# A change to a kernel

A Trainium2 kernel in Tile. Each change is traced through the code before it is run; then its result is given, and at the end why.

## The inputs

From the reference program:

~~~python
kernel_name = 'mk_gnn_resnorm_d2_gnn_r8_e5a633'
~~~

The reference program's inputs, by name, type and shape:

~~~text
x: float32 [6250, 256]
src: int32 [100000]
dst: int32 [100000]
L0_gnn_weight: float32 [512, 256]
L0_gnn_bias: float32 [256]
L1_gnn_W_gc: float32 [256, 256]
L1_gnn_b_gc: float32 [256]
L1_gnn_W_res: float32 [256, 256]
L1_gnn_b_res: float32 [256]
L1_gnn_Wg: float32 [256, 64]
L1_gnn_bg: float32 [64]
L1_gnn_w1: float32 [64, 256, 512]
L1_gnn_b1: float32 [64, 512]
L1_gnn_w2: float32 [64, 512, 256]
L1_gnn_b2: float32 [64, 256]
L1_gnn_gamma: float32 [256]
L1_gnn_beta: float32 [256]
~~~

## The kernel

This version passes the check below. Parts that the changes do not touch are left out, as marked.

~~~python
from contextlib import ExitStack
import concourse.bass as bass
import concourse.tile as tile
from concourse import mybir
from concourse.bass import ds
from concourse.masks import make_identity
from concourse._compat import with_exitstack
F32 = mybir.dt.float32
F16 = mybir.dt.float16
BF16 = mybir.dt.bfloat16
I32 = mybir.dt.int32
AF = mybir.ActivationFunctionType
OP = mybir.AluOpType
AX = mybir.AxisListType
PSUM = bass.MemoryType.PSUM
DRAM = bass.MemoryType.DRAM
P = 128
N = 6250
D = 256
E = 100000
# ... lines 21 to 24 left out
NT = (N + P - 1) // P
NCH = (E + P - 1) // P
ETAIL = E - (NCH - 1) * P
NPAD = NT * P
ACH, DCH = 200, 264
DENSE, EDGE, MORE = 448, 384, 368
ND = (EDGE + MORE + P - 1) // P
# ... lines 32 to 41 left out
OHB = 4
RBUF = (4, 6)
SECOND = {"x1": 2, "pT": 1, "t2": 2, "pB": 1, "pC": 1}
DX = D + NEXP
LAYER = {"xw": 3, "xb": 3, "po": 2, "o": 5, "rv": 2, "h3": 2}
# ... lines 47 to 50 left out
def edge_groups(c0, c1, width, most):
    groups = []
    while c0 < c1:
        g = 1
        while g < min(most, c1 - c0):
            e0, e1 = c0 * P, (c0 + g + 1) * P
            per = E * E / (2.0 * N * e1)
            if N * (e1 / E) ** 2 - N * (e0 / E) ** 2 + 1 + 5 * (e1 - e0) ** 0.5 / per > width:
                break
            g += 1
        groups.append((c0, g))
        c0 += g
# ... lines 63 to 69 stand in the diff
        e = c0 * P
        low.append(N * (e / E) ** 2 - 2.0 * N * e / E ** 2 * 5 * (e * (1 - e / E)) ** 0.5)
    last = []
    for t in range(NT):
        j = len(GGRP) - 1
        while j > 0 and low[j] >= (t + 1) * P:
            j -= 1
        last.append(j)
    need = [max([0] + [(t + 1) * P for t in range(NT) if last[t] < j]) for j in range(len(GGRP))]
    return last, need
TLAST, GNEED = tile_groups()
# ... lines 81 to 89 stand in the diff
            due = sorted((q for q in self.queue if q[0] <= self.now), key=lambda q: q[:2])
            if not due:
                return
            self.queue.remove(due[0])
            due[0][2]()
    def drain(self):
        while self.queue:
            self.advance()
class Track:
    def __init__(self, items, begin, end):
        self.items, self.n, self.done, self.begin, self.end = iter(items), len(items), 0, begin, end
    def at(self, step):
        due = self.n if step >= self.end else self.n * max(0, step + 1 - self.begin) // (self.end - self.begin)
        while self.done < due:
# ... lines 104 to 128 left out
):
    nc = tc.nc
    def inclusive_sums(pool, start, n, tag):
        cur, step = start, 1
        while step < n:
# ... lines 134 to 138 left out
    def ceil_div_p(pool, res, v, shape, tag):
        i = pool.tile(shape, I32, name=f"{tag}_i")
        nc.vector.tensor_scalar(i, v, float(P - 1), None, op0=OP.add)
# ... lines 142 to 164 left out
    gp = gpctx.enter_context(tc.tile_pool(name="gp", bufs=1, side="right"))
    acc = gp.tile([P, 2, NACC], F32, name="acc")
    deg = gp.tile([P, NT], F32, name="deg")
# ... lines 168 to 172 left out
    with ExitStack() as gctx:
# ... lines 174 to 180 left out
        ep1 = ep1ctx.enter_context(tc.tile_pool(name="ep1", bufs=1))
# ... lines 182 to 211 left out
        nothing = ep1.tile([P, 512], F32, name="nothing")
# ... lines 213 to 221 left out
        with tc.tile_pool(name="pl", bufs=1) as pl, tc.tile_pool(name="pps", bufs=1, space=PSUM) as pps:
# ... lines 223 to 241 left out
            first = pl.tile([P, NCH], F32, name="first")
            nc.vector.tensor_copy(first.rearrange("p (k c) -> p k c", k=2), pfirst[:, :, :half])
            base = pl.tile([P, NCH], F32, name="base")
            late = pl.tile([P, DCH], F32, name="late")
            groups = [(c0, c0, g) for c0, g in DGRP] + [(c0, c0, g) for c0, g in GGRP]
            runs = []
            for i, (c0, col, g) in enumerate(groups):
                if runs and runs[-1][3] == g and i not in (len(DGRP), 0):
                    runs[-1][4] += 1
                else:
                    runs.append([i, c0, col, g, 1])
            gbase = pl.tile([P, ng], F32, name="gbase")
            of_gathered = [r for r in runs if r[0] >= len(DGRP)]
            of_counted = [r for r in runs if r[0] < len(DGRP)]
# ... lines 256 to 265 left out
            nc.vector.tensor_sub(rel[:, DCH:], dst_f[:, DCH:], base[:, DCH:])
# ... lines 267 to 269 left out
            wins = slice(len(DGRP), ng)
            nc.vector.tensor_copy(base_i[:, wins], gbase[0:1, wins])
            nc.vector.tensor_scalar(wdst[:, wins], gbase[:, wins], iota_p, None, op0=OP.add)
# ... lines 273 to 276 left out
            nc.vector.memset(near[:, NG:], OUTSIDE)
            nc.vector.tensor_copy(near[:, :NG], rel[:, DCH:])
# ... lines 279 to 281 left out
            least = pl.tile([P, len(DGRP)], F32, name="least")
            for k, (a, b, lo_, hi_) in enumerate(((0, len(AGRP), 0, DENSE), (len(AGRP), len(DGRP), EDGE, EDGE + MORE))):
                v = least[:, a:b]
                nc.vector.tensor_scalar(v, gbase[:, a:b], float(-lo_), 0.0, op0=OP.add, op1=OP.max)
                nc.vector.tensor_scalar_min(v, v, float(hi_ - lo_ - DWIN))
                nc.vector.tensor_copy(base_i[:, a:b], least[0:1, a:b])
                nc.vector.scalar_tensor_tensor(v, v, float(lo_), gbase[:, a:b], op0=OP.add, op1=OP.not_equal)
            nc.vector.tensor_reduce(bad[:, 2:3], least, AX.X, OP.max)
            nc.vector.tensor_tensor(late, dst_f[:, :DCH], first[:, 1 : DCH + 1], op=OP.is_gt)
            nc.vector.tensor_reduce(bad[:, 3:4], late, AX.X, OP.max)
            nc.vector.tensor_sub(rel[:, :DCH], dst_f[:, :DCH], base[:, :DCH])
            out_w = pl.tile([P, NCH], F32, name="out_w")
            nc.vector.tensor_scalar(out_w[:, :DCH], rel[:, :DCH], float(DWIN), None, op0=OP.is_ge)
            nc.vector.tensor_scalar(out_w[:, DCH:], rel[:, DCH:], float(P), None, op0=OP.is_ge)
            nc.vector.scalar_tensor_tensor(out_w, rel, 0.0, out_w, op0=OP.is_lt, op1=OP.add)
            real = pl.tile([P, 1], F32, name="real")
            nc.vector.tensor_scalar(real, iota_p, float(ETAIL), None, op0=OP.is_lt)
            nc.vector.tensor_mul(out_w[:, NCH - 1 :], out_w[:, NCH - 1 :], real)
            nc.vector.tensor_reduce(bad[:, 0:1], out_w, AX.X, OP.max)
            nc.vector.tensor_tensor(need, gbase[:, len(DGRP) :], need, op=OP.is_lt)
            nc.vector.tensor_reduce(bad[:, 1:2], need, AX.X, OP.max)
            nc.vector.tensor_reduce(doubt, bad, AX.X, OP.max)
            hi_i = pl.tile([P, NCH], I32, name="hi_i")
            nc.vector.tensor_single_scalar(hi_i, src_i, 7, op=OP.arith_shift_right)
            nc.vector.memset(hi[:, NCH:], OUTSIDE)
            nc.vector.memset(lo[:, NCH:], 0.0)
            nc.vector.tensor_copy(hi[:, :NCH], hi_i)
            lo_i = pl.tile([P, NCH], I32, name="lo_i")
            nc.vector.tensor_single_scalar(lo_i, src_i, P - 1, op=OP.bitwise_and)
            nc.vector.tensor_copy(lo[:, :NCH], lo_i)
            nc.vector.scalar_tensor_tensor(rel[:, :DCH], hi_i[:, :DCH], float(DWIN), rel[:, :DCH],
                                           op0=OP.mult, op1=OP.add)
            nc.vector.tensor_scalar(real, real, -OUTSIDE, OUTSIDE, op0=OP.mult, op1=OP.add)
            nc.vector.tensor_add(hi[:, NCH - 1 : NCH], hi[:, NCH - 1 : NCH], real)
        cv = core.rearrange("(p r) d -> p r d", p=P)
        fills = [cv[:, r0 : r0 + 14, :] for r0 in range(0, 2 * NT, 14)]
        ordered = {mybir.EngineType.PE, mybir.EngineType.DVE, mybir.EngineType.Activation, mybir.EngineType.SP}
        trips = []
# ... lines 320 to 326 stand in the diff
                if turned is not None:
                    turned()
            def add():
# ... lines 330 to 337 stand in the diff
            return oh
        def dense_product(steps, psd, parts, side, windows):
            pd = {(h, w): psd.tile([P, b - a], F32, name=f"pd{h}{w}") for h in range(2) for w, (_, a, b, _) in enumerate(windows)}
            nxt = []
            def one(t, half):
                while half == 0 and len(nxt) < 3 and t + len(nxt) < NT:
                    nxt.append(parts(t + len(nxt)))
# ... lines 345 to 352 left out
            def add():
# ... lines 354 to 357 left out
            return [lambda t=t, k=k: one(t, k) for t in range(NT) for k in range(2)] + [lambda: steps.after(1, add)]
# ... lines 359 to 362 left out
        def any_order(table, counts):
            with ExitStack() as c:
                wk = c.enter_context(tc.tile_pool(name="wkx", bufs=2))
                ps = c.enter_context(tc.tile_pool(name="psx", bufs=2, space=PSUM))
                with tc.For_i(0, trips[0], 1) as ch:
# ... lines 368 to 385 left out
                    for w0_ in range(0, NPAD, P):
                        tw = wk.tile([P, 1], F32, name="tw")
                        nc.vector.tensor_scalar(tw, to, float(-w0_), None, op0=OP.add)
                        oh = wk.tile([P, P], F32, name="ohx")
                        nc.vector.tensor_scalar(oh, iota_row, tw, None, op0=OP.is_equal)
                        px = ps.tile([P, 2, P], F32, name="px")
# ... lines 392 to 395 left out
                        if counts:
                            pc = ps.tile([P, NT], F32, name="pc")
                            nc.tensor.matmul(pc[:, 0:1], oh, ones[:, 0:1], start=True, stop=True)
                            a = deg[:, w0_ // P : w0_ // P + 1]
                            nc.vector.tensor_add(a, a, pc[:, 0:1])
        xtv = x_t.rearrange("(k p) n -> p k n", p=P)
        x3v = x3_rows.rearrange("n s c -> n (s c)")
        h3v = h3_rows.rearrange("n h s c -> n (h s c)")
        def held(free, name):
# ... lines 405 to 411 stand in the diff
            yield 2
            yield from held(free, "xb")
# ... lines 414 to 419 stand in the diff
                nc.tensor.matmul(po, agg(k), w0[:, 2 + k, :], start=(k == 0), stop=(k == 1))
            yield 2
            if used is not None:
                used()
            yield from held(free, "o")
            o = wk.tile([P, D], F32, name="o", bufs=LAYER["o"])
            nc.vector.scalar_tensor_tensor(o, po, rdeg, xw, op0=OP.mult, op1=OP.add)
            free["xw"] += 1
            free["po"] += 1
# ... lines 429 to 436 left out
            nc.vector.reciprocal(ss, ss)
            nc.vector.scalar_tensor_tensor(o, o, ss, xb, op0=OP.mult, op1=OP.add)
            free["xb"] += 1
# ... lines 440 to 446 left out
            nc.vector.reciprocal(sd, sd)
# ... lines 448 to 450 left out
            nc.sync.dma_start(x1_rows[row, :], o)
            yield from held(free, "h3")
# ... lines 453 to 455 left out
            nc.scalar.activation(part[0], ov, AF.Copy, scale=rsq_out)
            yield 2
            yield from held(free, "rv")
            rv = wk.tile([P, 2, P], F32, name="rv", bufs=LAYER["rv"])
            nc.vector.scalar_tensor_tensor(rv, ov, rsq_out, part[0], op0=OP.mult, op1=OP.subtract)
            free["o"] += 1
            yield 1
            nc.scalar.copy(part[1], rv)
            yield 1
            nc.vector.tensor_sub(part[2], rv, part[1])
            free["rv"] += 1
            yield 1
            nc.sync.dma_start(h3v[row, :], h3.rearrange("p h s c -> p (h s c)"))
            free["h3"] += 1
        def staged(steps, gen):
            def go():
                wait = next(gen, None)
                if wait is not None:
                    steps.after(wait, go)
            go()
        with ExitStack() as c:
            wk = c.enter_context(tc.tile_pool(name="wkg", bufs=2))
            ps1 = c.enter_context(tc.tile_pool(name="ps1", bufs=1, space=PSUM))
            ps2 = c.enter_context(tc.tile_pool(name="ps2", bufs=2, space=PSUM))
            nbuf, xgrp = 9, 0
            while GGRP[xgrp][0] - DCH < FIRST:
                xgrp += 1
            xch = GGRP[xgrp][0]
            bufs = []
            rsq_out = wk.tile([P, NT], F32, name="rsq_out", bufs=1)
            rdegs = wk.tile([P, NT], F32, name="rdegs", bufs=1)
            ohp = None
            steps = Steps()
            complete = [-1]
            free = dict(LAYER)
            def edge_rows(pool, ch, dt):
                oh = pool.tile([P, P], dt, name="oh")
                r = rel[:, ch : ch + 1]
                if dt == F32 and ch % 2 and ch - DCH > 12:
                    nc.vector.tensor_scalar(oh, iota_row, r, None, op0=OP.is_equal)
                else:
                    nc.scalar.activation(oh, iota_row, AF.Abs, bias=r, scale=-1.0)
                    nc.scalar.activation(oh, oh, AF.Relu, bias=ones[:, 0:1], scale=-1.0)
# ... lines 499 to 504 stand in the diff
                    ohw = wk.tile([P, P], F32, name="ohw", bufs=2)
                    nc.vector.tensor_scalar(ohw, iota_row, wlo[:, j : j + 1], None, op0=OP.is_equal)
# ... lines 507 to 517 stand in the diff
                def more_rows(ch):
                    if ch >= NCH:
                        return
                    i = ch - DCH
                    if ch < xch:
                        ready.append(edge_rows(ohf, ch, F32))
                    else:
                        if i % OHB == 0 or near_now[0] is None:
                            near_now[0] = near4(ohp, i - i % OHB)
                        ready.append(near_now[0][:, :, i % OHB])
                near_now = [None]
                with tc.tile_pool(name="stf", bufs=1, side="right") as stf, \
                        tc.tile_pool(name="ohf", bufs=6, side="right") as ohf:
# ... lines 531 to 533 left out
                    for i in range(ahead):
                        more_rows(DCH + i)
                    for g_, (c0, g) in enumerate(GGRP[:xgrp]):
                        po = ps2.tile([P, D + 1], F32, name="po")
                        for ch in range(c0, c0 + g):
# ... lines 539 to 542 left out
                            nc.tensor.matmul(po, ready.pop(0), r, start=(ch == c0), stop=(ch == c0 + g - 1))
                            if ch == c0 + g - 1:
                                group_end(g_, po)
                            yield ch - DCH
                for i in range(ahead):
                    more_rows(xch + i)
                for g_, (c0, g) in enumerate(GGRP):
                    if g_ < xgrp:
                        continue
                    po = ps2.tile([P, D + 1], F32, name="po")
                    for ch in range(c0, c0 + g):
# ... lines 554 to 556 left out
                        oh = ready.pop(0)
                        for s in (2, 0, 1) if ch == c0 else (0, 1, 2):
                            w = D + (s == 2)
                            nc.tensor.matmul(po[:, :w], oh, r[:, s * D : s * D + w], start=(ch == c0 and s == 2),
                                             stop=(ch == c0 + g - 1 and s == 2))
                        if ch == c0 + g - 1:
                            group_end(g_, po)
                        yield ch - DCH
            def three(wx, t0):
# ... lines 566 to 572 left out
                nc.scalar.copy(x3[:, :n, 0, :], v)
# ... lines 574 to 576 left out
                nc.scalar.copy(x3[:, :n, 1, :], v)
# ... lines 578 to 581 left out
            def own(wx, psx, t):
                row = slice(t * P, (t + 1) * P)
                tt = wx.tile([P, 2, P], F32, name="tt")
                nc.sync.dma_start(tt, xtv[:, :, row])
                yield 4
                po = psx.tile([P, D], F32, name="px")
                for k in range(2):
                    nc.tensor.matmul(po, tt[:, k, :], w0[:, k, :], start=(k == 0), stop=(k == 1))
                yield 2
                xw = wx.tile([P, D], F32, name="xwo")
                nc.scalar.copy(xw, po)
                yield 2
                nc.sync.dma_start(xw_rows[row, :], xw)
# ... lines 595 to 608 left out
            def counts(ohc, psa):
                where = {}
                for j, (c0, g) in enumerate(DGRP):
# ... lines 612 to 614 left out
                def prepare(ch):
                    if ch >= DCH:
# ... lines 617 to 622 left out
                def add(j, pa):
# ... lines 624 to 628 left out
                    nc.scalar.copy(adj[:, :, ds(b + 1, DWIN - 1)], pa[:, :, 1:])
                def one(ch):
                    for k in range(0, 3) if ch == 0 else (2,):
                        prepare(ch + k)
                    j, first, last = where[ch]
# ... lines 634 to 636 left out
                    nc.tensor.matmul(pa[0].rearrange("p t w -> p (t w)"), low, places.pop(ch), start=first, stop=last)
                    by_source(low, high)
                    if last:
                        steps.after(2, lambda pa=pa[0]: add(j, pa))
                return [lambda ch=ch: one(ch) for ch in range(DCH)]
            def sources():
                made = {}
                def prepare(c0):
                    if c0 < NCH:
# ... lines 646 to 650 left out
                def one(c0):
                    for k in (0, 1) if c0 == DCH else (1,):
                        prepare(c0 + k * OHB)
                    ohs, ohh = made.pop(c0)
                    for k in range(min(OHB, NCH - c0)):
                        by_source(ohs[:, :, k], ohh[:, :, k])
                return [lambda c0=c0: one(c0) for c0 in range(DCH, NCH, OHB)]
            def by_destination(psg):
# ... lines 659 to 666 left out
                def add():
                    for w, (_, _, n, t) in enumerate(pieces):
                        a = deg[:n, t : t + 1]
                        nc.vector.tensor_add(a, a, pg[:n, w : w + 1])
                return [lambda w=w, t0=t0: some(w, t0, min(t0 + 7, NT)) for w in range(len(pieces))
                        for t0 in range(0, NT, 7)] + [lambda: steps.after(2, add)]
            def out_degrees(ph, psf):
# ... lines 674 to 680 left out
                nc.vector.tensor_scalar_min(doubt, pf, 1.0)
                for k, n in enumerate((NCH, NT)):
                    nc.vector.tensor_scalar(extra[:, k : k + 1], doubt[0:1, :], float(n), None, op0=OP.mult)
                nc.vector.tensor_scalar(sound, doubt, -1.0, 1.0, op0=OP.mult, op1=OP.add)
                nc.vector.tensor_scalar_max(rsq_out, hist, 1.0)
                nc.scalar.activation(rsq_out, rsq_out, AF.Sqrt)
# ... lines 687 to 698 stand in the diff
                cx, ca, cb, hold, cd, cg = (ExitStack() for _ in range(6))
                wx3 = cx.enter_context(tc.tile_pool(name="wx3", bufs=7))
                rows_of_g = gathered()
                next(rows_of_g)
                tracks = [Track([lambda t0=t0: staged(steps, three(wx3, t0)) for t0 in range(0, NT, 2)], 0, X_END)]
                size = 420
                tracks.append(Track([lambda v=v, a=a: nc.vector.memset(v[:, a : min(a + size, v.shape[1])], 0.0)
                                     for v, a0 in ((flat_a, by_pool), (flat_b, 0))
                                     for a in range(a0, v.shape[1], size)], 2, X_END + 4))
                due, wl, psl = 0.0, None, None
                psa, todo, dense_done = [None], list(range(ND, NT)) + list(range(ND)), 0
                def dense(end, adj, n, to):
# ... lines 711 to 716 left out
                    return Track(dense_product(steps, psd, parts, lambda x3, s, h: x3[:, s, h * P : (h + 1) * P],
                                               [(adj, 0, n, to)]), steps.now + 1, end)
                def work(i):
                    nonlocal due, wl, psl, ohp, dense_done
                    if i == X_END + 9:
                        cx.close()
                        st = c1.enter_context(tc.tile_pool(name="st", bufs=1))
                        for k in range(nbuf):
                            bufs.append(st.tile([P, 3 * D + 1], BF16, name=f"rows3{k}"))
# ... lines 726 to 730 left out
                        psx = ca.enter_context(tc.tile_pool(name="psx1", bufs=1, space=PSUM))
                        psa[0] = ca.enter_context(tc.tile_pool(name="psa", bufs=3, space=PSUM))
                        wx = ca.enter_context(tc.tile_pool(name="wx", bufs=3))
                        every = counts(ohc, psa)
                        tracks.append(Track(every[:ACH], i, A_END - 4))
                        tracks.append(Track(every[ACH:], A_END + 1, END - 4))
                        tracks.append(Track([lambda t=t: staged(steps, own(wx, psx, t)) for t in range(NT)],
                                            i + 4, A_END - 12))
                        tracks.append(Track(sources(), i + 8, END - 4))
                    if i == A_END:
                        ca.close()
                        psa[0] = cb.enter_context(tc.tile_pool(name="psb", bufs=2, space=PSUM))
                        tracks.append(dense(DA_END, adj_a, DENSE, 0))
                    if i == END:
                        cb.close()
                        with tc.tile_pool(name="psf", bufs=1, space=PSUM) as psf:
                            out_degrees(ph[0], psf)
                        hold.close()
                        wl = c1.enter_context(tc.tile_pool(name="wl", bufs=2))
                        psl = c1.enter_context(tc.tile_pool(name="psl", bufs=1, space=PSUM))
                        psg = cg.enter_context(tc.tile_pool(name="psg", bufs=1, space=PSUM))
                        tracks.append(Track(by_destination(psg), END + 4, DA_END))
                    for v in tracks:
                        v.at(i)
                    if i == DA_END + 3:
                        dense_done = DENSE // P
                        cd.close()
                        cg.close()
                        tracks.append(dense(DB_END, adj_b, MORE, EDGE))
                    if i == DB_END + 3:
                        dense_done = ND
# ... lines 762 to 771 stand in the diff
                while True:
                    work(i)
                    if i == END + 40:
                        for k, n in enumerate((NCH, NT)):
                            trips.append(nc.values_load(extra[0:1, k : k + 1], min_val=0, max_val=n))
                    if i < NG - 1:
                        next(rows_of_g)
                    elif not todo and not steps.queue:
# ... lines 780 to 785 left out
        nc.vector.tensor_scalar(deg, deg, sound, None, op0=OP.mult)
        any_order(x, True)
        nc.vector.tensor_scalar_max(rsq_in, deg, 1.0)
        nc.scalar.activation(rsq_in, rsq_in, AF.Sqrt)
        nc.vector.reciprocal(rsq_in, rsq_in)
        with ExitStack() as c:
            wk = c.enter_context(tc.tile_pool(name="wkr", bufs=1))
            ps = c.enter_context(tc.tile_pool(name="psr", bufs=1, space=PSUM))
            with tc.For_i(0, trips[1], 1) as t:
                agg = wk.tile([P, 2, P], F32, name="agg")
                nc.vector.tensor_copy(agg, acc[:, :, ds(t * P, P)])
                a = acc[:, :, ds(t * P, P)]
                nc.vector.tensor_sub(a, agg, agg)
                rdeg = wk.tile([P, 2], F32, name="rdeg")
                nc.vector.tensor_copy(rdeg[:, 0:1], deg[:, ds(t, 1)])
                nc.vector.tensor_copy(rdeg[:, 1:2], hist[:, ds(t, 1)])
                nc.vector.tensor_scalar_max(rdeg, rdeg, 1.0)
                nc.scalar.activation(rdeg[:, 1:2], rdeg[:, 1:2], AF.Sqrt)
                nc.vector.reciprocal(rdeg, rdeg)
                for _ in layer1(wk, ps, ds(t * P, P), lambda k: agg[:, k, :], rdeg[:, 0:1], rdeg[:, 1:2], dict(LAYER)):
                    pass
        ep1ctx.close()
        rt = gctx.enter_context(tc.tile_pool(name="rt", bufs=1))
# ... lines 809 to 818 left out
        for n, w in (("wres", L1_gnn_W_res), ("wgc", L1_gnn_W_gc)):
            wt = rt.tile([P, 2, DX], F32, name=n)
            nc.scalar.dma_start(wt[:, :, :D], w.rearrange("(k p) n -> p k n", p=P))
            wide.append(wt)
# ... lines 823 to 827 left out
        def widen(wk, ps):
            for w in wide:
                for k in range(2):
                    pn = ps.tile([P, 2, P], F32, name="pT")
# ... lines 832 to 835 left out
                    nc.scalar.copy(wt, pn)
                    yield 1
                    pc = ps.tile([P, NEXP], F32, name="pC")
# ... lines 839 to 841 left out
                    nc.scalar.copy(w[:, k, D:], pc)
# ... lines 843 to 849 left out
            pc = ps.tile([P, NEXP], F32, name="pC")
# ... lines 851 to 865 left out
        nc.vector.tensor_scalar(enum, iota_row[:, :NEXP], float(-NEXP), None, op0=OP.add)
# ... lines 867 to 873 left out
        tile_no = rt.tile([P, NT], F32, name="tile_no")
        nc.gpsimd.iota(tile_no, pattern=[[1, NT]], base=0, channel_multiplier=0,
                       allow_small_or_imprecise_dtypes=True)
        live = rt.tile([P, NT], F32, name="live")
        nc.vector.memset(live, 1.0)
        nc.vector.tensor_scalar(live[:, NT - 1 :], iota_p, float(rows(NT - 1)), None, op0=OP.is_lt)
        twice = rt.tile([P, 2], F32, name="twice")
        for s in range(2):
            nc.vector.tensor_scalar(twice[:, s : s + 1], iota_p, 2.0, float(s + 1), op0=OP.mult, op1=OP.add)
        def mixed(*lists):
            lists = [list(v) for v in lists]
            while any(lists):
# ... lines 886 to 892 stand in the diff
            nc.sync.dma_start(x1, x1_rows[row, :])
            yield 4
            yield from held(free, "pT")
            pn = ps.tile([P, 2, P], F32, name="pT")
            for k in range(2):
                nc.tensor.transpose(pn[:, k, :], x1[:, k * P : (k + 1) * P], ident)
            free["x1"] += 1
            yield 2
            yield from held(free, "t2")
            t2 = wk.tile([P, 2, P], F32, name="t2", bufs=SECOND["t2"])
            nc.scalar.copy(t2, pn)
            free["pT"] += 1
            yield 2
            yield from held(free, "pB")
            pr = pq.tile([P, DX], F32, name="pR")
# ... lines 908 to 913 stand in the diff
            free["t2"] += 1
            yield 2
            xl = wk.tile([P, DX], F32, name="xl")
            nc.scalar.activation(xl, pg, AF.Copy, scale=rsq)
            yield 1
            lg = xl[:, D:]
            sel = wk.tile([P, 2, NEXP], BF16, name="sel", bufs=3)
            at = wk.tile([P, 2], F32, name="at", bufs=3)
# ... lines 922 to 925 left out
            for s in range(2):
                first += [
                    lambda s=s: vec.tensor_reduce(top_t(s), lg, AX.X, OP.max),
                    lambda s=s: vec.scalar_tensor_tensor(tmp, lg, top_t(s), enum, op0=OP.is_equal, op1=OP.mult),
                    lambda s=s: vec.tensor_reduce(at[:, s : s + 1], tmp, AX.X, OP.min),
                    lambda s=s: vec.tensor_scalar(sel[:, s, :], enum, at[:, s : s + 1], None, op0=OP.is_equal)]
                if s == 0:
                    first.append(lambda: vec.scalar_tensor_tensor(lg, sel[:, 0, :], -1e30, lg, op0=OP.mult, op1=OP.add))
            if last is not None:
                first += [lambda s=s: vec.tensor_scalar(sel[:, s, :], sel[:, s, :], last, None, op0=OP.mult)
                          for s in range(2)]
            first += [lambda: vec.tensor_add(both, sel[:, 0, :], sel[:, 1, :]),
                      lambda: vec.tensor_scalar(place, at, float(CAP), float(NEXP * CAP + P), op0=OP.mult, op1=OP.add)]
            if last is not None:
                first.append(lambda: vec.tensor_scalar(place, place, last, None, op0=OP.mult))
            mixed(first, *([waiting.pop(0)] if waiting else []))
            free["pB"] += 1
            nc.sync.dma_start(xx_tok[row, :], xl[:, :D])
            yield 5
            yield from held(free, "pC")
            pc = ps.tile([P, NEXP], F32, name="pC")
# ... lines 947 to 950 left out
            slot = wk.tile([P, 2], F32, name="slot")
# ... lines 952 to 956 left out
            second = [
                lambda: vec.tensor_tensor(rank, sel, pc[:, None, :].to_broadcast([P, 2, NEXP]), op=OP.mult),
                lambda: vec.tensor_add(sofar, sofar, both),
                lambda: vec.tensor_reduce(slot, rank, AX.X, OP.add),
# ... lines 961 to 969 left out
            waiting.append(second)
            for _ in range(10 if last is None else 0):
                if second in waiting:
                    yield 1
            if second in waiting:
                waiting.remove(second)
                mixed(second)
            free["pC"] += 1
            yield 4
            rs = wk.tile([P, 2, 2, P], BF16, name="rs", bufs=3)
            for s in range(2):
                nc.scalar.activation(rs[:, s, 0, :], rw[:, s, :], AF.Copy, scale=twice[:, s : s + 1])
                nc.scalar.activation(rs[:, s, 1, :], rw[:, s, :], AF.Copy, scale=number)
            yield 3
            to_table([(rs[:, s, :, :], blk[:, s, :]) for s in range(2)])
        with ExitStack() as c:
            st = c.enter_context(tc.tile_pool(name="st2", bufs=1))
            ohg = c.enter_context(tc.tile_pool(name="ohg2", bufs=4))
# ... lines 988 to 990 left out
            nbuf, ng2 = 12, NCH - DCH
            bufs = [st.tile([P, 2, 3, P], BF16, name=f"rows3{i}") for i in range(nbuf)]
            steps = Steps()
            complete = [-1]
            free = dict(SECOND)
            def gathered3():
                ready = [near4(ohg, 0), near4(ohg, OHB)]
                for g_, (c0, g) in enumerate(GGRP):
                    po = both_po[:, g_ % 2, :, :]
                    for ch in range(c0, c0 + g):
                        i = ch - DCH
                        r = bufs[ch % nbuf]
                        gather_rows(r.rearrange("p h s c -> p (h s c)"), h3v, src_i[:, ch : ch + 1])
                        if i % OHB == 0 and i + 2 * OHB < ng2:
                            ready.append(near4(ohg, i + 2 * OHB))
                        oh = ready[0][:, :, i % OHB]
                        if i % OHB == OHB - 1:
                            ready.pop(0)
                        for s in range(3):
                            nc.tensor.matmul(po, oh, r[:, :, s, :], start=(ch == c0 and s == 0),
# ... lines 1011 to 1020 stand in the diff
                nc.sync.dma_start(x3, h3_rows[t * P : (t + 1) * P])
                return x3
            D2_END = 116
            T_GAP = (ng2 - D2_END - 12) / NT
            with tc.manual_schedule(engines=ordered), ExitStack() as c2:
                cd = ExitStack()
                psd = cd.enter_context(tc.tile_pool(name="psd2", bufs=1, space=PSUM))
                dense = Track(dense_product(steps, psd, parts3, lambda x3, s, h: x3[:, h, s, :],
                                            [(adj_a, 0, DENSE, 0), (adj_b, 0, MORE, EDGE)]), 2, D2_END)
                staged(steps, widen(wk, ps1))
                made, waiting, pw = [], [], []
                def to_table(pairs):
                    for rw, blk in pairs:
                        for i in range(2):
                            nc.tensor.matmul(pw[i], rw[:, i, :], blk, start=not made, stop=(len(made) == 2 * NT - 1))
                        made.append(rw)
                rows_of_g = gathered3()
                i, t, due = 0, 0, 0.0
                while i < ng2 or len(made) < 2 * NT or steps.queue:
                    if i < ng2:
                        next(rows_of_g)
                    dense.at(i)
                    if i == D2_END + 3:
                        cd.close()
# ... lines 1045 to 1059 stand in the diff
                        nc.sync.dma_start(v, zero[:, None, :].to_broadcast([P, v.shape[1], D]))
                    i += 1
                for _ in rows_of_g:
                    pass
                assert not fills
                for k in range(2):
# ... lines 1066 to 1069 left out
        with ExitStack() as c:
            wk = c.enter_context(tc.tile_pool(name="wkr2", bufs=1))
            ps = c.enter_context(tc.tile_pool(name="psr2", bufs=1, space=PSUM))
            with tc.For_i(0, trips[1], 1) as t:
                agg = wk.tile([P, 2, P], F32, name="agg")
                nc.vector.tensor_copy(agg, acc[:, :, ds(t * P, P)])
                col = wk.tile([P, 4], F32, name="col")
                for k, v in enumerate((rsq_in, live, tile_no)):
                    nc.vector.tensor_copy(col[:, k : k + 1], v[:, ds(t, 1)])
                best = wk.tile([P, 2], F32, name="best")
                def add_table(pairs):
                    pw = [ps.tile([P, NBLK], F32, name=f"pw{i}") for i in range(2)]
# ... lines 1082 to 1086 left out
                for _ in layer2(wk, ps, ps, ds(t * P, P), lambda k: agg[:, k, :], col[:, 0:1], lambda s: best[:, s : s + 1],
# ... lines 1088 to 1095 left out
    give = route.tile([P, NBLK + 2], I32, name="give")
# ... lines 1097 to 1100 left out
    with ExitStack() as c:
        rp = c.enter_context(tc.tile_pool(name="rp", bufs=1))
        wk = c.enter_context(tc.tile_pool(name="wkr", bufs=3))
        ps = c.enter_context(tc.tile_pool(name="psr", bufs=1, space=PSUM))
# ... lines 1105 to 1109 left out
        nc.vector.tensor_scalar(gate1, ex, 1.0, None, op0=OP.add)
        nc.vector.reciprocal(gate1, gate1)
# ... lines 1112 to 1114 left out
        ptot = ps.tile([P, NEXP], F32, name="ptot")
# ... lines 1116 to 1125 left out
        nc.vector.scalar_tensor_tensor(units[:, 1, :], units[:, 0, :], -2.0, nblk, op0=OP.mult, op1=OP.add)
# ... lines 1127 to 1131 left out
        for k in range(2):
            nc.vector.scalar_tensor_tensor(place[:, k, :], iota_row[:, :NEXP], float(BPE), place[:, k, :],
                                           op0=OP.mult, op1=OP.add)
        for k, done in enumerate((WSTATIC, NSTATIC)):
            nc.vector.tensor_scalar(more[:, k : k + 1], upto[k][0:1, NEXP - 1 : NEXP], float(-done), 0.0,
                                    op0=OP.add, op1=OP.max)
# ... lines 1138 to 1208 left out
    def unit(k, wk, ps, w1t, w2t, b2b, ix, xb, bias):
        nh = 2 - k
        pt = ps.tile([P, 2, 2, P], F32, name="pt")
# ... lines 1212 to 1241 left out
        for h in range(nh):
            po = ps.tile([P, D], F32, name="po")
# ... lines 1244 to 1252 left out
    with ExitStack() as c:
        wp = c.enter_context(tc.tile_pool(name="wp", bufs=4))
        gk = c.enter_context(tc.tile_pool(name="gkm", bufs=1))
        wk = c.enter_context(tc.tile_pool(name="wkm", bufs=3))
        ps = c.enter_context(tc.tile_pool(name="psm", bufs=2, space=PSUM))
# ... lines 1258 to 1293 left out
    with ExitStack() as c:
        fp = c.enter_context(tc.tile_pool(name="fp", bufs=1))
        wk = c.enter_context(tc.tile_pool(name="wkf", bufs=6))
# ... lines 1297 to 1317 left out
        with tc.manual_schedule(engines=ordered):
            with tc.tile_pool(name="pacc", bufs=1, space=PSUM) as pacc, tc.tile_pool(name="pd", bufs=3, space=PSUM) as pd:
# ... lines 1320 to 1363 left out
            with tc.tile_pool(name="pz", bufs=8, space=PSUM) as pz:
# ... lines 1365 to 1405 left out
                np_, lag, ahead = len(pairs), 2, 6
# ... lines 1407 to 1428 left out
def kernel(**inputs):
# ... lines 1430 to 1442 left out
    for name, v in laid:
        a = _np.ascontiguousarray(v)
        arrays[f"in_{name}_dram"] = a
        args.append(nc.dram_tensor(f"in_{name}_dram", a.shape, _mybir.dt.from_np(a.dtype), kind="ExternalInput").ap())
    for i, (shape, dtype) in enumerate(_OUTS):
        dt = _mybir.dt.from_np(_np.dtype(dtype))
        args.append(nc.dram_tensor(f"out_{i}_dram", shape, dt, kind="ExternalOutput").ap())
# ... lines 1450 to 1454 left out
~~~

## The check

Each version is built for the chip and then run in the instruction-level simulator with its race detector on. The run must end, and the outputs must be finite and agree with the reference within bounds. A version can fail by a data race, a semaphore race, a deadlock, NaN or inf, wrong values, a read of memory that it has not written, or a refusal by the build. The simulator fills memory that was never written with NaN and refuses most reads of bytes that still belong to an earlier tile. Tile gives a tile its slot at its first write; tiles of one tag take their slots in the order in which the code first writes them, while other ready work may be reordered; a deadlock over slots is found when the kernel is built. The race detector takes semaphore waits and drains, with what follows from them, as order. Queue order serves between TensorE's matmuls and transposes, except in the row-tile case below; on another engine it does not order a compute instruction's write after an earlier compute instruction's read, whatever the distance. It also counts as data races, when nothing orders them, two engines on one PSUM bank and 32-partition quadrant, reads included; two matmuls from different row tiles of one tiling mode into one bank and quadrant; and two Pool instructions in which different Q7 cores both read or both write the same 16 partitions, the cores being counted from each operand's start partition. A wait on an engine's compute instruction covers its earlier compute instructions. Most reads of SBUF or PSUM bytes last written under another tensor's name are refused, padding included.

## Change 1, to the kernel above

~~~diff
--- before.py
+++ after.py
@@ -63,7 +63,8 @@
     return groups
 AGRP = edge_groups(0, ACH, DWIN, DMAXG)
 DGRP = AGRP + edge_groups(ACH, DCH, DWIN, DMAXG)
-GGRP = edge_groups(DCH, NCH, P, 16)
+FINE = 24
+GGRP = edge_groups(DCH, NCH - FINE, P, 16) + edge_groups(NCH - FINE, NCH, P, 4)
 def tile_groups():
     low = []
     for c0, _ in GGRP:
@@ -81,9 +82,10 @@
 NG = NCH - DCH
 class Steps:
     def __init__(self):
-        self.now, self.queue = 0, []
+        self.now, self.queue, self.n = 0, [], 0
     def after(self, steps, fn):
-        self.queue.append((self.now + steps, len(self.queue), fn))
+        self.n += 1
+        self.queue.append((self.now + steps, self.n, fn))
     def advance(self):
         self.now += 1
         while True:
@@ -320,7 +322,7 @@
         def gather_rows(r, table, index):
             nc.gpsimd.indirect_dma_start(out=r, out_offset=None, in_=table,
                                          in_offset=bass.IndirectOffsetOnAxis(ap=index, axis=0))
-        def group_sums(steps, sums, pt, j, turned=None):
+        def group_sums(steps, sums, pt, j, turned=None, lag=(3, 5)):
             def turn():
                 for h in range(2):
                     nc.tensor.transpose(pt[:, h, :], sums[:, h * P : (h + 1) * P], ident)
@@ -330,8 +332,8 @@
                 b = nc.vector.value_load(base_i[0:1, j : j + 1], min_val=0, max_val=N - 1)
                 a = acc[:, :, ds(b, P)]
                 nc.vector.tensor_add(a, a, pt)
-            steps.after(3, turn)
-            steps.after(5, add)
+            steps.after(lag[0], turn)
+            steps.after(lag[1], add)
         def near4(pool, c0):
             oh = pool.tile([P, P, OHB], BF16, name="oh4")
             nc.vector.tensor_tensor(oh, iota_lo, near[:, None, c0 : c0 + OHB].to_broadcast([P, P, OHB]), op=OP.is_equal)
@@ -405,7 +407,7 @@
             while not free[name]:
                 yield 1
             free[name] -= 1
-        def layer1(wk, ps, row, agg, rdeg, rsq_out, free, used=None):
+        def layer1(wk, ps, row, agg, rdeg, rsq_out, free, used=None, ready=None, begin=None):
             yield from held(free, "xw")
             xw = wk.tile([P, D], F32, name="xw", bufs=LAYER["xw"])
             nc.sync.dma_start(xw, xw_rows[row, :])
@@ -414,6 +416,10 @@
             xb = wk.tile([P, D], F32, name="xb", bufs=LAYER["xb"])
             nc.sync.dma_start(xb, x[row, :])
             yield 2
+            while ready is not None and not ready():
+                yield 1
+            if begin is not None:
+                begin()
             yield from held(free, "po")
             po = ps.tile([P, D], F32, name="po1", bufs=LAYER["po"])
             for k in range(2):
@@ -499,6 +505,7 @@
                 return oh
             def group_end(g_, po):
                 j = len(DGRP) + g_
+                lag = (1, 1, 3, 5, 5, 6) if GGRP[g_][0] + GGRP[g_][1] < NCH - FINE else (0, 0, 0, 0, 2, 2)
                 sums = wk.tile([P, D + 1], F32, name="sums")
                 pt = ps1.tile([P, 3, P], F32, name="pt")
                 def turned():
@@ -507,11 +514,11 @@
                     ohn = wk.tile([P, NT], F32, name="ohn", bufs=2)
                     nc.vector.tensor_scalar(ohn, iota_row[:, :NT], whi[:, j : j + 1], sums[:, D:],
                                             op0=OP.is_equal, op1=OP.mult)
-                    steps.after(1, lambda: nc.tensor.matmul(pt[:, 2, :NT], ohw, ohn, start=True, stop=True))
-                steps.after(1, lambda: nc.scalar.copy(sums, po))
-                group_sums(steps, sums, pt[:, :2, :], j, turned)
-                steps.after(5, lambda: nc.vector.tensor_add(deg, deg, pt[:, 2, :NT]))
-                steps.after(6, lambda: complete.__setitem__(0, g_))
+                    steps.after(lag[0], lambda: nc.tensor.matmul(pt[:, 2, :NT], ohw, ohn, start=True, stop=True))
+                steps.after(lag[1], lambda: nc.scalar.copy(sums, po))
+                group_sums(steps, sums, pt[:, :2, :], j, turned, lag[2:4])
+                steps.after(lag[4], lambda: nc.vector.tensor_add(deg, deg, pt[:, 2, :NT]))
+                steps.after(lag[5], lambda: complete.__setitem__(0, g_))
             def gathered():
                 ahead = 4
                 ready = []
@@ -687,12 +694,14 @@
                 nc.vector.reciprocal(rsq_out, rsq_out)
             def first_layer(t, wl, psl):
                 rdeg = rdegs[:, t : t + 1]
-                nc.vector.tensor_scalar_max(rdeg, deg[:, t : t + 1], 1.0)
-                nc.vector.reciprocal(rdeg, rdeg)
                 row = slice(t * P, (t + 1) * P)
+                def begin():
+                    nc.vector.tensor_scalar_max(rdeg, deg[:, t : t + 1], 1.0)
+                    nc.vector.reciprocal(rdeg, rdeg)
                 staged(steps, layer1(wl, psl, row, lambda k: acc[:, k, row], rdeg, rsq_out[:, t : t + 1], free,
                                      lambda: nc.scalar.copy(acc[:, :, row],
-                                                            nothing[:, : 2 * P].rearrange("p (h c) -> p h c", h=2))))
+                                                            nothing[:, : 2 * P].rearrange("p (h c) -> p h c", h=2)),
+                                     lambda: TLAST[t] <= complete[0], begin))
             X_END, A_END, END = 44, 262, 320
             DA_END, DB_END, B_GAP = 386, 476, 3.8
             with tc.manual_schedule(engines=ordered), ExitStack() as c1:
@@ -762,10 +771,10 @@
                         cd.close()
                     if i > END + 2 and i >= due:
                         for t in todo:
-                            if TLAST[t] <= complete[0] and (t >= ND or t < dense_done):
+                            if TLAST[t] <= complete[0] + 1 and (t >= ND or t < dense_done):
                                 first_layer(t, wl, psl)
                                 todo.remove(t)
-                                due = max(due, i - 2) + B_GAP
+                                due = max(due, i - 2) + (B_GAP if i < NG - 8 else 1)
                                 break
                     steps.advance()
                 i = 0
@@ -886,7 +895,7 @@
                 for v in lists:
                     if v:
                         v.pop(0)()
-        def layer2(wk, ps, pq, row, agg, rsq, top_t, last, number, free, waiting, to_table):
+        def layer2(wk, ps, pq, row, agg, rsq, top_t, last, number, free, waiting, to_table, ready=None):
             vec = nc.vector
             yield from held(free, "x1")
             x1 = wk.tile([P, D], F32, name="x1", bufs=SECOND["x1"])
@@ -908,6 +917,8 @@
             for k in range(2):
                 nc.tensor.matmul(pr, t2[:, k, :], wres[:, k, :], start=(k == 0), stop=False)
             nc.tensor.matmul(pr, full_bf[:3, :], bias3, start=False, stop=True)
+            while ready is not None and not ready():
+                yield 1
             pg = pq.tile([P, DX], F32, name="pG")
             for k in range(2):
                 nc.tensor.matmul(pg, agg(k), wgc[:, k, :], start=(k == 0), stop=(k == 1))
@@ -1011,10 +1022,11 @@
                                              stop=(ch == c0 + g - 1 and s == 2))
                         if ch == c0 + g - 1:
                             sums = wk.tile([P, D], F32, name="sums")
-                            steps.after(1, lambda po=po, sums=sums: nc.scalar.copy(sums, po.rearrange("p h c -> p (h c)")))
+                            lag = (1, 3, 5, 6) if c0 + g < NCH - FINE else (0, 0, 0, 1)
+                            steps.after(lag[0], lambda po=po, sums=sums: nc.scalar.copy(sums, po.rearrange("p h c -> p (h c)")))
                             pt = ps1.tile([P, 2, P], F32, name="pt")
-                            group_sums(steps, sums, pt, len(DGRP) + g_)
-                            steps.after(6, lambda g_=g_: complete.__setitem__(0, g_))
+                            group_sums(steps, sums, pt, len(DGRP) + g_, None, lag[1:3])
+                            steps.after(lag[3], lambda g_=g_: complete.__setitem__(0, g_))
                         yield i
             def parts3(t):
                 x3 = wk.tile([P, 2, 3, P], BF16, name="x3", bufs=5)
@@ -1045,15 +1057,16 @@
                         psq = c2.enter_context(tc.tile_pool(name="psq", bufs=1, space=PSUM))
                         psw = c2.enter_context(tc.tile_pool(name="psw", bufs=1, space=PSUM))
                         pw += [psw.tile([P, NBLK], F32, name=f"pw{k}") for k in range(2)]
-                    if i > D2_END + 3 and i >= due and t < NT and TLAST[t] <= complete[0]:
+                    if i > D2_END + 3 and i >= due and t < NT and TLAST[t] <= complete[0] + 1:
                         row = slice(t * P, (t + 1) * P)
                         end = t == NT - 1
                         staged(steps, layer2(
                             wk, ps1, psq, row, lambda k, row=row: acc[:, k, row], rsq_in[:, t : t + 1],
                             lambda s, t=t: top[:, s, t : t + 1], live[:, t : t + 1] if end else None,
-                            tile_no[:, t : t + 1], free, waiting, to_table))
+                            tile_no[:, t : t + 1], free, waiting, to_table,
+                            lambda t=t: TLAST[t] <= complete[0]))
                         t += 1
-                        due = max(due, i - 4) + T_GAP
+                        due = max(due, i - 4) + (T_GAP if i < ng2 - 16 else 2)
                     steps.advance()
                     if i % 40 == 20 and fills:
                         v = fills.pop(0)
~~~

### Trace

1. The hunks, in order.
 - GGRP becomes a coarse list over 264..757 plus a fine list (at most 4 chunks per group) over 758..781.
 - `Steps` gets a counter `n` as tie-break.
 - `group_sums` takes `lag`; its default is the old (3, 5).
 - `layer1` gains `ready` and `begin`, called before `po1` is taken.
 - `group_end` picks lags per group. This touches `sums`, the PSUM tag `pt` in `ps1`, `acc`, `deg` and `complete`.
 - `first_layer` moves the `rdeg` writes into `begin`.
 - The start condition of layer 1 loosens by one group, and the spacing shortens at the end.
 - `layer2` gains `ready` before `pG`.
 - `gathered3` gets lags (0, 0, 0, 1) for late groups.
 - The layer 2 start condition and spacing change likewise.

2. Sizes of the coarse list. NCH = ceil(100000/128) = 782, so NCH - FINE = 758. With m chunks from c0, the test in `edge_groups` is 0.01024·m·(2·c0+m) + 1 + 0.009051·√m·(c0+m) > 128.
 - c0 = 264: m = 16 gives about 100, so 16. The same holds up to 328, which reaches 344.
 - The group starts then run 344 (15), 359 (15), 374 (14), 388 (14, total 127.87), 402 (13), 415 (13), 428 (12), 440 (12), 452 (12 gives 128.11, so 11), 463, 474, 485 (11 each).
 - 496 to 536 take 10 each, reaching 546. 546 to 591 take 9 each, reaching 600. 600 to 664 take 8 each, reaching 672.
 - At 672, m = 8 gives 129.2, so 7. Sevens continue through 749, where m = 7 gives about 127.0 by 107.9 + 18.1 + 1.
 - That reaches 756. There `min(most, c1 - c0)` is 2, so the last coarse group is 756..757.

3. Does 749 really take seven? 0.01024·7·1505 = 107.88; 0.0239466·756 = 18.10; plus 1 is 126.98, which is below 128. The tightest earlier margins are 0.13 at 388 and 0.11 at 452, both above the rounding used. So group A is 749..755 and group B is 756..757. The fine list then has six groups of four: with m = 4 near the end, about 64 + 1 + 14 stays under 128.

4. Lags in layer 1. The test is `GGRP[g_][0] + GGRP[g_][1] < NCH - FINE`. A ends at 756 < 758, so A has (1, 1, 3, 5, 5, 6). B ends at 758, which is not below 758, so B has (0, 0, 0, 0, 2, 2). `gathered` yields once per chunk and the loop takes one `work(i)` and one `next` per pass, so B's end comes two steps after A's.

5. Does `Steps` keep the order right within one late group? For a group ended at now = k, copy, turn and add carry key k. The next `advance` sets k+1 and runs copy, turn, add. `turned()` queues the `ohw` matmul at key k+1, which runs in the same advance. The `deg` add and `complete` are at k+2. Taken alone, a late group is ordered correctly.

6. Groups A and B together. Let A end at now = T.
 - A's queue: copy T+1, turn T+3, add T+5, `deg` T+5, complete T+6.
 - B ends at now = T+2. B's queue: copy, turn and add at T+2, `deg` and complete at T+4.
 - The advance that sets now = T+3 sorts by `q[:2]`: copy B (T+2), turn B (T+2), add B (T+2), then the T+3 entries.
 - During turn B, `turned()` appends the `ohw` matmul of B with key (now + 0) = T+3 and a fresh, larger `n`. Turn A also has key T+3, with a smaller `n` from two steps before.
 - So the emitted order is: transposes into B's `pt`, add B, transposes into A's `pt`, then the matmul into B's `pt[:, 2, :NT]`.

7. How many slots has `pt`? `ps1` is opened with `bufs=1`, and `pt = ps1.tile([P, 3, P], F32, name="pt")` overrides nothing. One slot serves both tiles. B's `pt` takes it at its first write. A's transposes need it next, which requires every access of B's `pt` to be over. Two of those are still to come: B's `ohw` matmul and `nc.vector.tensor_add(deg, deg, pt[:, 2, :NT])` at T+4.

8. Could the later PE matmul slip ahead of A's transposes? The section is under `tc.manual_schedule(engines=ordered)`, and `ordered` names `mybir.EngineType.PE`. TensorE therefore keeps the code's order: A's transposes stand in front of B's matmul. The Trainium skill's page on TensorE also states that only weight loads are pulled ahead, while matmuls stay in program order. The transposes wait for a slot whose release needs the matmul behind them. That is a cycle.

9. Would assigning the slot in the order of the `tile()` calls avoid it? Then A would own the slot first, and B's transposes would wait for A's add and `deg` add. Those depend on A's transposes, queued on PE behind B's. The cycle remains either way.

10. Were the old lags free of this? With all lags at (1, 1, 3, 5, 5, 6), a successor ending at T+d turns at T+d+3, and A's last `pt` read is at T+5. Within each group the order is uniform, and the old groups near the end were six or seven chunks long. The new mixture at a two-chunk group creates the inversion.

11. `complete` is a second fault. B sets it at T+4, before A's add at T+5, and A sets it back at T+6. A tile whose last group is A or B could pass `ready()` before A's sums are in `acc`.

12. Layer 2 at the same pair: `gathered3` has no `turned`, so copy, turn and add of B all run before turn A. B's `pt` is finished when A's is first written, so no slot cycle appears there. `complete` has the same early value (B at T+3, A's add at T+5).

13. The remaining places, briefly. `begin` writes `rdeg` before `layer1` uses it as a scalar, so the moved write precedes its read. `any_order`'s follow-up calls `layer1` and leaves `ready` and `begin` at None. In `layer2`, the `ready` pause sits between the `pR` and `pG` tiles; each generator holds its "pB" token there, so no second `pR` is started.

14. Forecast: the slot cycle on `pt` in layer 1 rests on fixed constants, independent of the data, and would be met at build time, ahead of any value error from `complete`. A build-time deadlock is expected.

Verdict before the run: it deadlocks (chance of passing: 5 in 100).

### Result

The version deadlocked.

~~~text
DeadlockException: Deadlock detected!
Tile pt_13377 (needed by I-13437, InstMatmult from kernel.py::328) is waiting for a slot of tag 'pt' (without tag= or offset=, a tile's tag is its name) of pool 'ps1' (bufs=1); all of that tag's slots are held by pt_13419.
If the tiles on a line above must be live at the same time, raise bufs= for their tag or give some of them another tag.
  line 1463, in kernel: with _tile.TileContext(nc) as tc:
~~~

## Trying a fix

Step 7 found it: `pt_13377` is group 749..755's tile, whose `InstMatmult` at line 328 is its transpose; `pt_13419`, group 756..757's, holds the only slot of `ps1`. Starting short lags at 749..755 cures that and step 11's early `complete` in both layers.

~~~diff
--- before.py
+++ after.py
@@ -506,5 +506,5 @@
             def group_end(g_, po):
                 j = len(DGRP) + g_
-                lag = (1, 1, 3, 5, 5, 6) if GGRP[g_][0] + GGRP[g_][1] < NCH - FINE else (0, 0, 0, 0, 2, 2)
+                lag = (1, 1, 3, 5, 5, 6) if GGRP[g_][0] + GGRP[g_][1] < NCH - FINE - 4 else (0, 0, 0, 0, 2, 2)
                 sums = wk.tile([P, D + 1], F32, name="sums")
                 pt = ps1.tile([P, 3, P], F32, name="pt")
@@ -1023,5 +1023,5 @@
                         if ch == c0 + g - 1:
                             sums = wk.tile([P, D], F32, name="sums")
-                            lag = (1, 3, 5, 6) if c0 + g < NCH - FINE else (0, 0, 0, 1)
+                            lag = (1, 3, 5, 6) if c0 + g < NCH - FINE - 4 else (0, 0, 0, 1)
                             steps.after(lag[0], lambda po=po, sums=sums: nc.scalar.copy(sums, po.rearrange("p h c -> p (h c)")))
                             pt = ps1.tile([P, 2, P], F32, name="pt")
~~~

The limit becomes 754. The last long-lag group ends at 749 and sets `complete` six steps later, one step before group 749..755 ends. That group's `deg` add falls at T+2, just before 756..757 ends, so no `pt` uses cross. Later groups are four chunks apart. No tile or space total changes. The remaining risk is a second fault in left-out lines or in the paused layer generators, which hold tokens while they wait. Chance of passing: 80 in 100.

The patched version passed the check.

The pass confirms that the slot cycle on `pt` is gone. The patch cures it by giving 749..755 short lags too, so its uses of `pt` end before those of 756..757 begin. No part of the change is given up; only that group's wider spacing of copy, turn and add goes. The pass by itself does not show that the layer 2 hunk was needed or that the early `complete` did harm. The patched version was not run on a chip.

## Why change 1 failed

With a one-slot tag, no access of the tile written first may stand on an ordered queue behind the next tile's first write, or behind work that waits for that write. The rule follows from the slot behaviour given with the check and in step 7, and from `manual_schedule(engines=ordered)`. The message names no groups, but 749..755 and 756..757 are the only pair whose turns change places, and in layer 1 the patch that passed alters the lags of 749..755 alone.

The earlier passing kernel used one set of lags for every group, which kept each `ohw` matmul ahead of the next turn.

On a chip. The build stops while the instructions are being ordered, so no program exists and nothing reaches a chip.

The trace in hindsight. Steps 6 to 8 decided it; the group boundaries in steps 2 and 3 recount correctly. Step 10 is false in "the old groups near the end were six or seven chunks long": the old list runs 749, 756, 762, 768, 774, 780, so its last group, 780..781, has two chunks. Uniform lags protected it: with the earlier group ending at T, its matmul came at T+4 and the last group's turn at T+5.

Step 11's second fault was not seen in a run. The order it describes holds, but whether a harmful early read followed is not settled. The patched version removes the order: in layer 1 `complete` for 749..755 comes at T+2, after its add, and in layer 2 both fall in the advance to T+1, add first.

To carry over. When work delays become group-dependent and tiles share a one-slot tag, write out the emitted order at the boundary between the two delay sets, and check that no access of the tile written first stands on an ordered engine behind the next tile's first write, or behind work that waits for that write. An access on another engine may be emitted later if neither it nor anything in front of it there waits for that write or for work queued behind that write.
